# A change to a kernel

A Trainium2 kernel in raw Bass. Each change is traced through the code before it is run; then its result is given, and at the end why.

## The inputs

From the reference program:

~~~python
kernel_name = 'mk_flamingo_gated_d1_seqx_r2_9d30e7'
~~~

The reference program's inputs, by name, type and shape:

~~~text
x: float32 [4, 1024, 1024]
ctx_512: float32 [4, 1024, 256]
g_xattn: float32 [1]
g_ffn: float32 [1]
L0_xattn_W: float32 [1, 512]
L0_xattn_b: float32 [1]
L0_ffn_wg: float32 [1024, 8]
L0_ffn_W: float32 [8, 1024, 1024]
L0_ffn_b: float32 [8, 1024]
~~~

## The kernel

This version passes the check below. Parts that the changes do not touch are left out, as marked.

~~~python
from contextlib import ExitStack
import numpy as np
import concourse.bass as bass
from concourse import mybir
P = 128
F32 = mybir.dt.float32
F32R = mybir.dt.float32r
BF16 = mybir.dt.bfloat16
U32 = mybir.dt.uint32
I32 = mybir.dt.int32
ALU = mybir.AluOpType
ACT = mybir.ActivationFunctionType
AX = mybir.AxisListType
MIX = 0.6
EPS = 1e-5
def build(nc, x, ctx, g_xattn, g_ffn, mix_w, mix_b, wg, W, bias, out):
    B, S, H = x.shape
    D = ctx.shape[2]
    E = W.shape[0]
    N = B * S
    T = N // P
    K = H // P
    DC = D // P
    TB = S // P
    RING = 4
    assert (K, TB, DC) == (8, 8, 2) and T % RING == 0
    SLOTS = (N + E * (P - 1)) // P + 1
    assert SLOTS % RING == 0
    TAB = SLOTS + RING
    HALF = 512
    KH = K // 2
    G = 2 * K
    WP = 4
    NOBODY = 2 * N
    META = 4
    CG = 4
    NCG = T // CG
# ... lines 38 to 40 left out
    x1_rows = nc.dram_tensor("x1_rows", [N, H], F32, kind="Internal").ap()
    x1_t = x1_rows.rearrange("(b p c) h -> b c p h", b=B, c=TB)
    tok_rows = nc.dram_tensor("tok_rows", [N, META], F32, kind="Internal").ap()
    def tile_of(rows, t):
        return rows[bass.ds(t // TB, 1), bass.ds(t % TB, 1)].rearrange("b c p h -> (b c p) h")
    def group_of(rows, g):
        return rows[bass.ds(g // 2, 1), bass.ds(g % 2, 1)].rearrange("b a p h -> (b a p) h")
    w_blocks = W.rearrange("e (j p) h -> e j p h", p=P)
    st = ExitStack()
    with st:
        def sb(name, shape, dt=F32, where=st):
            return where.enter_context(nc.sbuf_tensor(name, shape, dt))
        def sem(name):
            return st.enter_context(nc.semaphore(name))
        ident = sb("ident", [P, P])
        w_raw = sb("w_raw", [P, K, H])
        bias_bc = sb("bias_bc", [P, 2, H])
        meta_gat = sb("meta_gat", [P, RING, META])
        slot_row = sb("slot_row", [P, TAB], U32)
        gather_row = sb("gather_row", [P, RING], U32)
        scatter_row = sb("scatter_row", [P, RING], U32)
        n_filled = sb("n_filled", [1, 1], I32)
        slot_tab = sb("slot_tab", [1, 2, TAB], I32)
        zone1 = ExitStack()
        with zone1:
            x_in = sb("x_in", [P, RING, H], F32, zone1)
            ctx_in = sb("ctx_in", [P, 2, CG * D], F32, zone1)
            ctx_tr = sb("ctx_tr", [P, CG, DC, P], F32, zone1)
            x1_tr = sb("x1_tr", [P, K, P], F32, zone1)
            zone1_end = nc.sbuf_base
        x_gat = sb("x_gat", [P, RING, H])
        xn = sb("xn", [P, H])
        xt_hi = sb("xt_hi", [P, K, P], F32R)
        xt_lo = sb("xt_lo", [P, K, P], F32R)
        res = sb("res", [P, 2, H])
        assert zone1_end <= nc.sbuf_base
        zone2 = ExitStack()
        with zone2:
            sb("even_weights", [P, 2, K, H], F32, zone2)
            tiles_zone = ExitStack()
            with tiles_zone:
                x1 = sb("x1", [P, RING, H], F32, tiles_zone)
                sig = sb("sig", [P, 2, H], F32, tiles_zone)
                sj = sb("sj", [P, 2, P, TB], F32, tiles_zone)
                tiles_end = nc.sbuf_base
            lane_hot = sb("lane_hot", [P, T, P], F32, zone2)
            slot_hot = sb("slot_hot", [P, T, TAB], F32, zone2)
            slot_val = sb("slot_val", [P, T, TAB], F32, zone2)
            sb("gap", [P, (tiles_end - nc.sbuf_base) // 4], F32, zone2)
            def sa(name, shape, dt=F32):
                return sb(name, shape, dt, zone2)
            ones = sa("ones", [P, P])
            ones_bf = sa("ones_bf", [P, P], BF16)
            rank_f = sa("rank_f", [P, P])
            rank_w = sa("rank_w", [P, P], BF16)
            wcol = sa("wcol", [P, 2 * DC])
            wj_bc = sa("wj_bc", [P, DC, P])
            gates = sa("gates", [P, 3])
            th = sa("th", [P, 2])
            c_sig = sa("c_sig", [P, 1])
            c_ln = sa("c_ln", [P, 1])
            half_b = sa("half_b", [P, 1])
            minus_half = sa("minus_half", [P, T])
            wg_sb = sa("wg_sb", [P, K, E])
            wg_mean = sa("wg_mean", [P, E])
            wg_c = sa("wg_c", [P, K, E])
            ln_raw = sa("ln_raw", [P, RING, 2, 6])
            ln_mv = sa("ln_mv", [P, RING, 2])
            ln_rs = sa("ln_rs", [P, RING, 4])
            ln_b = sa("ln_b", [P, RING])
            x1_raw = sa("x1_raw", [P, RING, 2, 6])
            si = sa("si", [P, T])
            mv_ring = sa("mv_ring", [P, RING, 2])
            x1_mv = sa("x1_mv", [P, T, 2])
            iota_lane = sa("iota_lane", [P, P])
            iota_slot = sa("iota_slot", [P, TAB])
            iota_full = sa("iota_full", [P, T])
            iota_pick = sa("iota_pick", [P, E])
            pick = sa("pick", [P, E, T])
            onehot = sa("onehot", [P, E, T], BF16)
            scaled = sa("scaled", [P, E, T])
            upto = sa("upto", [P, E, T])
            place = sa("place", [P, E, T])
            seg = sa("seg", [P, E, T])
            full = sa("full", [P, E, T])
            top = sa("top", [P, T])
            top_pick = sa("top_pick", [P, T])
            esum = sa("esum", [P, T])
            rstd = sa("rstd", [P, T])
            pos = sa("pos", [P, T], I32)
            slot = sa("slot", [P, T], I32)
            lane = sa("lane", [P, T], I32)
            row = sa("row", [P, T])
            tok = sa("tok", [P, T, META])
            n_slots = sa("n_slots", [P, E])
            slot_end = sa("slot_end", [P, E])
            slot_start = sa("slot_start", [P, E])
            first_slot = sa("first_slot", [1, E])
            cmp_a = sa("cmp_a", [1, TAB, E])
            cmp_b = sa("cmp_b", [1, TAB, E])
            tab_f = sa("tab_f", [1, 3, TAB])
            zone2_end = nc.sbuf_base
        wt = sb("wt", [P, 2, 2, K, H], F32R)
        assert zone2_end <= nc.sbuf_base
        bank = [st.enter_context(nc.psum_tensor(f"bank{i}", [P, HALF], F32)) for i in range(8)]
        out_ps = bank[0:2]
        xt_ps = bank[2:4]
        w_ps = bank[4:8]
        ctx_ps, sj_ps, si_ps, mean_ps, lg_ps = bank[0:2], bank[4], bank[5], bank[6], bank[7]
        rank_ps, total_ps = bank[0][:, 0:E * T], bank[0][:, E * T:2 * E * T]
        row_ps = bank[1]
        x_landed = [sem(f"x_landed{r}") for r in range(RING)]
        ctx_landed = [sem(f"ctx_landed{r}") for r in range(2)]
        x1_stored = [sem(f"x1_stored{r}") for r in range(RING)]
        w_landed = [sem(f"w_landed{j}") for j in range(K)]
        row_landed = [sem(f"row_landed{r}") for r in range(RING)]
        row_stored = [sem(f"row_stored{r}") for r in range(2)]
        meta_landed = [sem(f"meta_landed{r}") for r in range(RING)]
        gates_landed = sem("gates_landed")
        wcol_landed = sem("wcol_landed")
        wg_landed = sem("wg_landed")
        bias_landed = sem("bias_landed")
        tok_stored = sem("tok_stored")
        pool_step = sem("pool_step")
        dve_step = sem("dve_step")
        pool_passed = sem("pool_passed")
        dve_passed = sem("dve_passed")
        masks_ready = sem("masks_ready")
        tanh_ready = sem("tanh_ready")
        scales_ready = sem("scales_ready")
        wj_ready = sem("wj_ready")
        mean_ready = sem("mean_ready")
        wgc_ready = sem("wgc_ready")
        ctx_turned = sem("ctx_turned")
        ctx_copied = sem("ctx_copied")
        sj_summed = sem("sj_summed")
        sj_ready = sem("sj_ready")
        sig_ready = sem("sig_ready")
        raw_ready = sem("raw_ready")
        mv_ready = sem("mv_ready")
        lin_ready = sem("lin_ready")
        x1_ready = sem("x1_ready")
        raw1_ready = sem("raw1_ready")
        mv1_ready = sem("mv1_ready")
        mv_kept = sem("mv_kept")
        x1_turned = sem("x1_turned")
        x1_copied = sem("x1_copied")
        logits_ready = sem("logits_ready")
        iotas_ready = sem("iotas_ready")
        onehot_ready = sem("onehot_ready")
        less_max = sem("less_max")
        rstd_ready = sem("rstd_ready")
        scaled_ready = sem("scaled_ready")
        exp_ready = sem("exp_ready")
        gate_ready = sem("gate_ready")
        ranks_ready = sem("ranks_ready")
        slots_ready = sem("slots_ready")
        hot_ready = sem("hot_ready")
        rows_summed = sem("rows_summed")
        rows_ready = sem("rows_ready")
        slots_told = sem("slots_told")
        w_turned = sem("w_turned")
        w_hi_ready = sem("w_hi_ready")
        w_lo_ready = sem("w_lo_ready")
        xn_ready = sem("xn_ready")
        xt_turned = [sem(f"xt_turned{g}") for g in range(2)]
# ... lines 207 to 213 left out
        LAST = T // RING - 1
        CTX_LOOPS = NCG - 2
        Q = T // 4
        W0_FIRST, W0_SECOND = 2, 4
        @block.sync
        def _(sp):
# ... lines 220 to 223 left out
            sp.dma_start(gates[:, 2:3], mix_b.unsqueeze(0).to_broadcast([P, 1])).then_inc(gates_landed, 16)
            with nc.allow_non_contiguous_dma(reason="512 weights, once, as columns"):
                sp.dma_start(wcol[:, :], mix_w.rearrange("a (c p) -> p (a c)", p=P)).then_inc(wcol_landed, 16)
            for r in range(RING):
# ... lines 228 to 230 left out
            sp.dma_start(ctx_in[:, 0, :], group_of(ctx_t, 2)).then_inc(ctx_landed[0], 16)
            def tiles(i, ctx_par=None, more_x=True):
                for r in range(RING):
                    t = RING * i + r
                    sp.wait_ge(x1_ready, t + 1)
                    if more_x:
                        sp.dma_start(x_in[:, r, :], tile_of(x_t, t + RING)).then_inc(x_landed[r], 16)
                    sp.dma_start(tile_of(x1_t, t), x1[:, r, :]).then_inc(x1_stored[r], 16)
                    if r == 0 and ctx_par is not None:
                        sp.wait_ge(ctx_turned, i + 2)
                        sp.dma_start(ctx_in[:, ctx_par, :], group_of(ctx_t, i + 3)).then_inc(ctx_landed[ctx_par], 16)
                    if isinstance(i, int) and i >= LAST - 1:
                        j = RING * (i - LAST + 1) + r
                        sp.dma_start(w_raw[:, j, :], w_blocks[0, j]).then_inc(w_landed[j], 16)
# ... lines 245 to 255 left out
            def load_weights(e):
                for j in range(K):
                    sp.wait_ge(w_turned, G * (e - 1) + 2 * j + 2)
                    sp.dma_start(w_raw[:, j, :], w_blocks[e, j]).then_inc(w_landed[j], 16)
            def load_bias(e):
                sp.wait_ge(w_lo_ready, G * e + 1)
                sp.dma_start(bias_bc[:, bass.ds(e % 2, 1), :].rearrange("p a h -> p (a h)"),
                             bias[bass.ds(e, 1), :].to_broadcast([P, H])).then_inc(bias_landed, 16)
            load_weights(1)
            with sp.Fori(1, E - 1) as e:
# ... lines 266 to 269 left out
        def _(pool):
            steps = [0]
            def link(ins):
                steps[0] += 1
                ins.then_inc(pool_step, 1)
                pool.wait_ge(pool_step, steps[0])
# ... lines 276 to 282 left out
            link(nc.gpsimd.affine_select(out=rank_f[:, :], in_=ones[:, :], compare_op=ALU.is_gt, fill=0.0,
                                         base=0, pattern=[[1, P]], channel_multiplier=-1))
            nc.gpsimd.tensor_scalar(rank_w[:, :], rank_f[:, :], -1.0, None, ALU.add).then_inc(masks_ready, 1)
            pool.wait_ge(scales_ready, 1)
            def settled(done, value):
                pool.wait_ge(done, value)
                pool.sem_inc(pool_passed, 1)
            def linear(t, r):
                first = steps[0] + 5 * t
                settled(mv_ready, t + 1)
                nc.gpsimd.tensor_scalar(ln_rs[:, r, 0:1], ln_mv[:, r, 1:2], EPS, None, ALU.add).then_inc(pool_step, 1)
                settled(pool_step, first + 1)
                nc.gpsimd.tensor_tensor(ln_rs[:, r, 1:2], ln_rs[:, r, 0:1], minus_half[:, 0:1],
# ... lines 296 to 299 left out
                settled(pool_step, first + 3)
                nc.gpsimd.tensor_scalar(ln_rs[:, r, 3:4], ln_rs[:, r, 2:3], 1.0, None, ALU.add).then_inc(pool_step, 1)
                nc.gpsimd.tensor_scalar(ln_b[:, r:r + 1], ln_mv[:, r, 0:1], ln_rs[:, r, 2:3], -1.0,
                                        ALU.mult, ALU.mult).then_inc(pool_step, 1)
# ... lines 304 to 314 left out
            nc.gpsimd.iota(row[:, :].rearrange("p (b c) -> p b c", c=TB), [[S, B], [1, TB]], base=-NOBODY,
                           channel_multiplier=TB, allow_small_or_imprecise_dtypes=True).then_inc(iotas_ready, 1)
            with pool.Fori(0, T // RING) as i:
                for r in range(RING):
# ... lines 319 to 324 left out
            link(nc.gpsimd.tensor_tensor(tok[:, :, 2], x1_mv[:, :, 0], rstd[:, :], ALU.mult))
            nc.gpsimd.tensor_scalar(tok[:, :, 2], tok[:, :, 2], -1.0, None, ALU.mult).then_inc(rstd_ready, 1)
            pool.wait_ge(less_max, 1)
            nc.gpsimd.tensor_tensor(scaled[:, :, :], scaled[:, :, :], rstd[:, :].unsqueeze(1).to_broadcast([P, E, T]),
# ... lines 329 to 337 left out
            def gather(t, r, nth):
                nc.gpsimd.tensor_copy(gather_row[:, r:r + 1], slot_row[:, bass.ds(t, 1)]).then_inc(pool_step, 1)
                settled(pool_step, base + nth + 1)
                nc.gpsimd.indirect_dma_start(
                    out=x_gat[:, r, :], out_offset=None, in_=x1_rows,
                    in_offset=bass.IndirectOffsetOnAxis(ap=gather_row[:, r:r + 1], axis=0),
                    bounds_check=N - 1, oob_is_err=False).then_inc(row_landed[r], 16)
                nc.gpsimd.indirect_dma_start(
                    out=meta_gat[:, r, :], out_offset=None, in_=tok_rows,
                    in_offset=bass.IndirectOffsetOnAxis(ap=gather_row[:, r:r + 1], axis=0),
                    bounds_check=N - 1, oob_is_err=False).then_inc(meta_landed[r], 16)
            def scatter(t, r, nth):
                nc.gpsimd.tensor_copy(scatter_row[:, r:r + 1], slot_row[:, bass.ds(t, 1)]).then_inc(pool_step, 1)
                settled(pool_step, base + nth + 1)
                nc.gpsimd.indirect_dma_start(
                    out=out_rows, out_offset=bass.IndirectOffsetOnAxis(ap=scatter_row[:, r:r + 1], axis=0),
                    in_=res[:, r % 2, :], in_offset=None,
                    bounds_check=N - 1, oob_is_err=False).then_inc(row_stored[r % 2], 16)
            AHEAD = RING - 1
            for r in range(AHEAD):
                gather(r, r, r)
            pool.wait_ge(slots_told, 1)
            with pool.Fori(0, SLOTS // RING) as i:
                for r in range(RING):
                    t = RING * i + r
                    kind = pool.value_load(slot_tab[0:1, 0, bass.ds(t, 1)], min_val=0, max_val=2)
                    with pool.If(kind > 0):
                        settled(res_ready[1], t)
                        gather(t + AHEAD, (r + AHEAD) % RING, AHEAD + 2 * t)
                        pool.wait_ge(res_ready[0], t + 1)
                        settled(res_ready[1], t + 1)
                        scatter(t, r, AHEAD + 2 * t + 1)
                    with pool.Else():
                        pool.nop()
            filled = pool.value_load(n_filled[0:1, 0:1], min_val=E, max_val=SLOTS - 1)
# ... lines 373 to 375 left out
        def _(act):
            act.wait_ge(gates_landed, 48)
            nc.scalar.activation(th[:, :], gates[:, 0:2], ACT.Tanh).then_inc(tanh_ready, 1)
            def ctx_copy(g):
                act.wait_ge(ctx_turned, g + 1)
                for b in range(2):
                    last = nc.scalar.activation(
                        ctx_tr[:, 2 * b:2 * b + 2, :, :].rearrange("p c d n -> p (c d n)"), ctx_ps[b][:, :], ACT.Copy)
                last.then_inc(ctx_copied, 1)
            def sj_copy(g):
                act.wait_ge(sj_summed, g + 1)
                nc.scalar.activation(
                    sj[:, bass.ds((g // 2) % 2, 1), :, bass.ds(CG * (g % 2), CG)].rearrange("p a n c -> p c (a n)"),
                    sj_ps[:, :].rearrange("p (c n) -> p c n", c=CG), ACT.Identity, bias=half_b[:, 0:1])
                nc.scalar.activation(si[:, bass.ds(CG * g, CG)], si_ps[:, 0:CG], ACT.Identity,
                                     bias=half_b[:, 0:1]).then_inc(sj_ready, 1)
            def sigmoid(t, r):
                act.wait_ge(sj_ready, 2 * (t // TB) + 2)
                nc.scalar.activation(
                    sig[:, r % 2, :], sj[:, bass.ds((t // TB) % 2, 1), :, :].rearrange("p a n c -> p (a n c)"),
                    ACT.Sigmoid, bias=si[:, bass.ds(t, 1)]).then_inc(sig_ready, 1)
            act.wait_ge(scales_ready, 1)
            for g in range(2):
                ctx_copy(g)
                sj_copy(g)
            sigmoid(0, 0)
            def tiles(i, more_ctx, last=False):
                for r in range(RING):
                    t = RING * i + r
                    if more_ctx and r == 0:
                        ctx_copy(i + 2)
                    if not (last and r == RING - 1):
                        act.wait_ge(x1_ready, t)
                        sigmoid(t + 1, (r + 1) % RING)
                    if more_ctx and r == 1:
                        sj_copy(i + 2)
                    for g in range(2):
                        act.wait_ge(x1_turned, 2 * t + g + 1)
                        nc.scalar.activation(x1_tr[:, KH * g:KH * (g + 1), :].rearrange("p k n -> p (k n)"),
                                             xt_ps[g][:, :], ACT.Copy).then_inc(x1_copied, 1)
            with act.Fori(0, CTX_LOOPS) as i:
                tiles(i, True)
            for i in range(CTX_LOOPS, LAST):
                tiles(i, False)
            tiles(LAST, False, last=True)
            def cut_high(e, g, par):
                act.wait_ge(w_turned, G * e + g + 1)
                j, kh = g // 2, g % 2
                nc.scalar.activation(
                    wt[:, bass.ds(par, 1), 0, KH * kh:KH * (kh + 1), P * j:P * (j + 1)]
                    .rearrange("p a k o -> p (a k) o"),
                    w_ps[g % WP][:, :].rearrange("p (k o) -> p k o", k=KH), ACT.Copy).then_inc(w_hi_ready, 1)
            def normalise(t, r):
                act.wait_ge(row_landed[r], 16 * ((t - r) // RING + 1))
                act.wait_ge(meta_landed[r], 16 * ((t - r) // RING + 1))
                nc.scalar.activation(xn[:, :], x_gat[:, r, :], ACT.Identity,
                                     bias=meta_gat[:, r, 2:3], scale=meta_gat[:, r, 1:2]).then_inc(xn_ready, 1)
            def xt_high(t, g, first=False):
                act.wait_ge(xt_turned[g], t + 1)
                if not first:
                    act.wait_ge(xt_used if g == 0 else sum_ready[1], t)
                nc.scalar.activation(xt_hi[:, KH * g:KH * (g + 1), :].rearrange("p k n -> p (k n)"),
                                     xt_ps[g][:, :], ACT.Copy).then_inc(xt_hi_ready[g], 1)
            for g in range(WP):
                cut_high(0, g, 0)
            act.wait_ge(scaled_ready, 1)
            nc.scalar.activation(scaled[:, :, :], scaled[:, :, :], ACT.Exp).then_inc(exp_ready, 1)
            for g in range(WP, 12):
# ... lines 444 to 447 left out
            for g in range(2):
                xt_high(0, g, first=True)
            act.wait_ge(slots_told, 1)
            with act.Fori(0, SLOTS // RING) as i:
                for r in range(RING):
                    t = RING * i + r
                    kind = act.value_load(slot_tab[0:1, 0, bass.ds(t, 1)], min_val=0, max_val=2)
                    with act.If(kind > 1):
                        e = act.value_load(slot_tab[0:1, 1, bass.ds(t, 1)], min_val=0, max_val=E - 1)
                        par = act.snap((e + 1) % 2)
                        normalise(t + 1, (r + 1) % RING)
                        for g in range(12):
                            cut_high(e + 1, g, par)
                        xt_high(t + 1, 0)
                        for g in range(12, G):
                            cut_high(e + 1, g, par)
                        xt_high(t + 1, 1)
                    with act.Else():
# ... lines 466 to 473 left out
        def _(dve):
            steps = [0]
            def link(ins):
                steps[0] += 1
                ins.then_inc(dve_step, 1)
                dve.wait_ge(dve_step, steps[0])
            dve.wait_ge(tanh_ready, 1)
            nc.vector.tensor_scalar(c_sig[:, :], th[:, 0:1], MIX, None, ALU.mult)
            nc.vector.tensor_scalar(c_ln[:, :], th[:, 0:1], 1.0 - MIX, None, ALU.mult)
            nc.vector.tensor_scalar(half_b[:, :], gates[:, 2:3], 0.5, None, ALU.mult).then_inc(scales_ready, 1)
            dve.wait_ge(wcol_landed, 16)
            for c in range(DC):
                last = nc.vector.tensor_copy(wj_bc[:, c, :], wcol[:, DC + c:DC + c + 1].to_broadcast([P, P]))
            last.then_inc(wj_ready, 1)
            dve.wait_ge(mean_ready, 1)
            link(nc.vector.tensor_reduce(wg_mean[:, :], mean_ps[:, 0:K * E].rearrange("p (k e) -> p e k", k=K),
# ... lines 490 to 494 left out
            def settled(done, value):
                dve.wait_ge(done, value)
                dve.sem_inc(dve_passed, 1)
            def stats(t, r):
                dve.wait_ge(x_landed[r], 16 * ((t - r) // RING + 1))
                nc.vector.bn_stats(ln_raw[:, r, 0, :], x_in[:, r, 0:HALF])
                nc.vector.bn_stats(ln_raw[:, r, 1, :], x_in[:, r, HALF:H]).then_inc(raw_ready, 1)
            def moments(t, r):
                settled(raw_ready, t + 1)
                nc.vector.bn_aggr(ln_mv[:, r, :], ln_raw[:, r, :, :].rearrange("p a b -> p (a b)")).then_inc(mv_ready, 1)
            def tiles(i, last=False):
                for r in range(RING):
                    t = RING * i + r
                    ahead = not (last and r >= RING - 2)
                    dve.wait_ge(sig_ready, t + 1)
                    dve.wait_ge(lin_ready, t + 1)
                    dve.wait_ge(x1_stored[r], 16 * ((t - r) // RING))
                    nc.vector.scalar_tensor_tensor(out=x1[:, r, :], in0=sig[:, r % 2, :], scalar=c_sig[:, 0:1],
                                                   in1=x_in[:, r, :], op0=ALU.mult, op1=ALU.add).then_inc(x1_ready, 1)
                    if ahead:
                        stats(t + 2, (r + 2) % RING)
                    dve.wait_ge(x1_ready, t + 1)
                    nc.vector.bn_stats(x1_raw[:, r, 0, :], x1[:, r, 0:HALF])
                    nc.vector.bn_stats(x1_raw[:, r, 1, :], x1[:, r, HALF:H]).then_inc(raw1_ready, 1)
                    if ahead:
                        moments(t + 2, (r + 2) % RING)
                    settled(raw1_ready, t + 1)
                    nc.vector.bn_aggr(mv_ring[:, r, :],
                                      x1_raw[:, r, :, :].rearrange("p a b -> p (a b)")).then_inc(mv1_ready, 1)
                dve.wait_ge(mv1_ready, RING * i + RING)
                nc.vector.tensor_copy(x1_mv[:, bass.ds(RING * i, RING), :], mv_ring[:, :, :]).then_inc(mv_kept, 1)
            for t in range(2):
                stats(t, t)
                moments(t, t)
            with dve.Fori(0, LAST) as i:
                tiles(i)
            tiles(LAST, last=True)
            def cut_low(e, g, par):
                dve.wait_ge(w_hi_ready, G * e + g + 1)
                j, kh = g // 2, g % 2
                where = wt[:, bass.ds(par, 1), :, KH * kh:KH * (kh + 1), P * j:P * (j + 1)]
                nc.vector.tensor_tensor(where[:, :, 1].rearrange("p a k o -> p (a k) o"),
                                        w_ps[g % WP][:, :].rearrange("p (k o) -> p k o", k=KH),
                                        where[:, :, 0].rearrange("p a k o -> p (a k) o").bitcast(F32),
                                        ALU.subtract).then_inc(w_lo_ready, 1)
            def mark(ins):
                steps[0] += 1
                ins.then_inc(dve_step, 1)
                return steps[0]
            def after(step):
                dve.wait_ge(dve_step, step)
            def by_token(ap):
                return ap.rearrange("p e t -> p t e")
            def per_token(ap):
                return ap.unsqueeze(1).to_broadcast([P, E, T])
            products = lg_ps[:, 0:E * T].rearrange("p (e t) -> p e t", e=E)
            link(nc.vector.memset(seg[:, :, :], 1.0))
            link(nc.vector.memset(seg[:, :, 0:1], 0.0))
            dve.wait_ge(logits_ready, T)
            link(nc.vector.reduce_max(top[:, :], by_token(products), AX.X))
            link(nc.vector.tensor_tensor(pick[:, :, :], products, per_token(top[:, :]), ALU.is_equal))
            dve.wait_ge(iotas_ready, 1)
            link(nc.vector.tensor_tensor(pick[:, :, :], pick[:, :, :],
                                         iota_pick[:, :].unsqueeze(2).to_broadcast([P, E, T]), ALU.mult))
            link(nc.vector.reduce_max(top_pick[:, :], by_token(pick[:, :, :]), AX.X))
            nc.vector.tensor_tensor(onehot[:, :, :], pick[:, :, :], per_token(top_pick[:, :]),
                                    ALU.is_equal).then_inc(onehot_ready, 1)
            nc.vector.tensor_tensor(scaled[:, :, :], products, per_token(top[:, :]), ALU.subtract).then_inc(less_max, 1)
            for g in range(W0_FIRST):
                cut_low(0, g, 0)
            dve.wait_ge(ranks_ready, 1)
            link(nc.vector.tensor_tensor_scan(upto[:, :, :].rearrange("p e t -> p (e t)"),
                                              seg[:, :, :].rearrange("p e t -> p (e t)"),
                                              total_ps, 0.0, ALU.mult, ALU.add))
            counted = mark(nc.vector.tensor_tensor(full[:, :, :], upto[:, :, T - 1:T].to_broadcast([P, E, T]),
                                                   iota_full[:, :].unsqueeze(1).to_broadcast([P, E, T]), ALU.is_gt))
            placed = mark(nc.vector.tensor_tensor(place[:, :, :], upto[:, :, :],
# ... lines 572 to 580 left out
            link(nc.vector.tensor_tensor(place[:, :, :], place[:, :, :], onehot[:, :, :], ALU.mult))
            with nc.allow_low_precision("whole numbers below 2**13"):
                link(nc.vector.reduce_sum(pos[:, :], by_token(place[:, :, :]), AX.X))
            for r in range(RING):
                dve.wait_ge(x1_stored[r], 16 * (T // RING))
            link(nc.vector.tensor_scalar(slot[:, :], pos[:, :], 7, None, ALU.arith_shift_right))
            nc.vector.tensor_scalar(lane[:, :], pos[:, :], P - 1, None, ALU.bitwise_and).then_inc(slots_ready, 1)
            dve.wait_ge(exp_ready, 1)
            link(nc.vector.reduce_sum(esum[:, :], by_token(scaled[:, :, :]), AX.X))
            link(nc.vector.reciprocal(esum[:, :], esum[:, :]))
            dve.wait_ge(rstd_ready, 1)
            nc.vector.tensor_scalar(tok[:, :, 0], esum[:, :], th[:, 1:2], None, ALU.mult).then_inc(gate_ready, 1)
            link(nc.vector.tensor_tensor(slot_hot[:, :, :], iota_slot[:, :].unsqueeze(1).to_broadcast([P, T, TAB]),
                                         slot[:, :].unsqueeze(2).to_broadcast([P, T, TAB]), ALU.is_equal))
# ... lines 595 to 619 left out
            link(nc.vector.reduce_sum(tab_f[:, 0, :], cmp_a[:, :, :], AX.X))
            nc.vector.tensor_scalar(slot_tab[:, 1, :], tab_f[:, 0, :], -1.0, None, ALU.add).then_inc(slots_told, 1)
            def xt_low(t, g):
                dve.wait_ge(xt_hi_ready[g], t + 1)
                nc.vector.tensor_tensor(xt_lo[:, KH * g:KH * (g + 1), :].rearrange("p k n -> p (k n)"),
                                        xt_ps[g][:, :],
                                        xt_hi[:, KH * g:KH * (g + 1), :].rearrange("p k n -> p (k n)").bitcast(F32),
                                        ALU.subtract).then_inc(xt_ready[g], 1)
            def finish(i, r, t, h, par):
                cols = slice(HALF * h, HALF * (h + 1))
                if h == 0:
                    dve.wait_ge(row_stored[r % 2], 32 * i + 16 * (r // 2))
                dve.wait_ge(sum_ready[h], t + 1)
                nc.vector.tensor_tensor(res[:, r % 2, cols], out_ps[h][:, :],
                                        bias_bc[:, bass.ds(par, 1), cols].rearrange("p a o -> p (a o)"),
                                        ALU.add).then_inc(biased, 1)
                dve.wait_ge(biased, 2 * t + h + 1)
                nc.vector.scalar_tensor_tensor(out=res[:, r % 2, cols], in0=res[:, r % 2, cols],
                                               scalar=meta_gat[:, r, 0:1], in1=x_gat[:, r, cols],
                                               op0=ALU.mult, op1=ALU.add).then_inc(res_ready[h], 1)
            for g in range(W0_SECOND, G):
                cut_low(0, g, 0)
            for g in range(2):
                xt_low(0, g)
            with dve.Fori(0, SLOTS // RING) as i:
                for r in range(RING):
                    t = RING * i + r
                    kind = dve.value_load(slot_tab[0:1, 0, bass.ds(t, 1)], min_val=0, max_val=2)
                    e = dve.value_load(slot_tab[0:1, 1, bass.ds(t, 1)], min_val=0, max_val=E - 1)
                    par = dve.snap(e % 2)
                    with dve.If(kind > 1):
                        nxt = dve.snap((e + 1) % 2)
                        dve.wait_ge(bias_landed, 16 * e + 16)
                        for g in range(8):
                            cut_low(e + 1, g, nxt)
                        finish(i, r, t, 0, par)
                        for g in range(8, 12):
                            cut_low(e + 1, g, nxt)
# ... lines 658 to 660 left out
                        xt_low(t + 1, 1)
                        finish(i, r, t, 1, par)
                    with dve.Else():
                        with dve.If(kind > 0):
                            dve.wait_ge(bias_landed, 16 * e + 16)
                            finish(i, r, t, 0, par)
                            for g in range(2):
                                xt_low(t + 1, g)
                            finish(i, r, t, 1, par)
                        with dve.Else():
                            dve.nop()
                        dve.nop()
        @block.tensor
        def _(pe):
            pe.wait_ge(masks_ready, 1)
            pe.wait_ge(wg_landed, 16)
            nc.tensor.matmul(mean_ps[:, 0:K * E], ones[:, :], wg_sb[:, :, :].rearrange("p k e -> p (k e)"),
                             start=True, stop=True).then_inc(mean_ready, 1)
            pe.wait_ge(wj_ready, 1)
            def turn_context(g, par):
                pe.wait_ge(ctx_landed[par], 16 * ((g - par) // 2 + 1))
                for c in range(CG):
                    for d in range(DC):
                        last = nc.tensor.transpose(ctx_ps[c // 2][:, P * (2 * (c % 2) + d):P * (2 * (c % 2) + d + 1)],
                                                   ctx_in[:, par, D * c + P * d:D * c + P * (d + 1)], ident[:, :])
                last.then_inc(ctx_turned, 1)
            def sum_context(g):
                pe.wait_ge(ctx_copied, g + 1)
                for d in range(DC):
                    nc.tensor.matmul(sj_ps[:, :].rearrange("p (c n) -> p c n", c=CG), wj_bc[:, d, :],
                                     ctx_tr[:, :, d, :], start=(d == 0), stop=(d == DC - 1))
                for c in range(CG):
                    for d in range(DC):
                        last = nc.tensor.matmul(si_ps[:, c:c + 1], ctx_tr[:, c, d, :], wcol[:, d:d + 1],
                                                start=(d == 0), stop=(d == DC - 1))
                last.then_inc(sj_summed, 1)
            for g in range(2):
                turn_context(g, g)
                pe.wait_ge(sj_ready, g)
                sum_context(g)
            pe.wait_ge(wgc_ready, 1)
            def tiles(i, ctx_par=None):
                for r in range(RING):
                    t = RING * i + r
                    if ctx_par is not None and r == 0:
                        turn_context(i + 2, ctx_par)
                    if ctx_par is not None and r == 1:
                        pe.wait_ge(sj_ready, i + 2)
                        sum_context(i + 2)
                    pe.wait_ge(x1_ready, t + 1)
                    for g in range(2):
                        for k in range(KH):
                            last = nc.tensor.transpose(xt_ps[g][:, P * k:P * (k + 1)],
                                                       x1[:, r, P * (KH * g + k):P * (KH * g + k + 1)], ident[:, :])
                        last.then_inc(x1_turned, 1)
                    pe.wait_ge(x1_copied, 2 * t + 2)
                    for k in range(K):
                        last = nc.tensor.matmul(
                            lg_ps[:, 0:E * T].rearrange("p (e t) -> p e t", e=E)[:, :, bass.ds(t, 1)]
                            .rearrange("p e a -> p (e a)"),
                            x1_tr[:, k, :], wg_c[:, k, :], start=(k == 0), stop=(k == K - 1))
                    last.then_inc(logits_ready, 1)
            with pe.Fori(0, CTX_LOOPS // 2) as ii:
                tiles(2 * ii, 0)
                tiles(2 * ii + 1, 1)
            for i in range(CTX_LOOPS, LAST + 1):
                tiles(i)
            def weight_group(e, g):
                j, kh = g // 2, g % 2
                if kh == 0:
                    pe.wait_ge(w_landed[j], 16 * e + 16)
                for k in range(KH):
                    c = KH * kh + k
                    last = nc.tensor.transpose(w_ps[g % WP][:, P * k:P * (k + 1)], w_raw[:, j, P * c:P * (c + 1)],
                                               ident[:, :])
                last.then_inc(w_turned, 1)
            def weight_groups(low, high):
                for g in range(low, high):
                    if g >= WP:
                        pe.wait_ge(w_lo_ready, g - WP + 1)
                    weight_group(0, g)
            pe.wait_ge(sj_ready, NCG)
            weight_groups(0, WP - 1)
            pe.wait_ge(onehot_ready, 1)
            hot = onehot[:, :, :].rearrange("p e t -> p (e t)")
            nc.tensor.matmul(rank_ps, rank_w[:, :], hot, start=True, stop=True)
            nc.tensor.matmul(total_ps, ones_bf[:, :], hot, start=True, stop=True).then_inc(ranks_ready, 1)
            pe.wait_ge(less_max, 1)
            weight_groups(WP - 1, WP + W0_FIRST)
            for q in range(4):
                pe.wait_ge(hot_ready, q + 1)
                for t in range(Q * q, Q * (q + 1)):
                    last = nc.tensor.matmul(row_ps[:, 0:TAB], lane_hot[:, t, :], slot_val[:, t, :],
                                            start=(t == 0), stop=(t == T - 1))
            last.then_inc(rows_summed, 1)
            weight_groups(WP + W0_FIRST, G)
            def turn(t):
                pe.wait_ge(xn_ready, t + 1)
                for g in range(2):
                    for k in range(KH):
                        last = nc.tensor.transpose(xt_ps[g][:, P * k:P * (k + 1)],
                                                   xn[:, P * (KH * g + k):P * (KH * g + k + 1)], ident[:, :])
                    last.then_inc(xt_turned[g], 1)
            def multiply(t, e, par, prepare):
                pe.wait_ge(w_lo_ready, G * e + G)
                for h in range(2):
# ... lines 767 to 769 left out
                    for k in range(K):
                        if h == 0 and k % KH == 0:
                            pe.wait_ge(xt_ready[k // KH], t + 1)
                        for n, (xs, part) in enumerate(((xt_hi, 0), (xt_hi, 1), (xt_lo, 0))):
                            last = nc.tensor.matmul(
                                out_ps[h][:, :], xs[:, k, :],
                                wt[:, bass.ds(par, 1), part, k, HALF * h:HALF * (h + 1)]
                                .rearrange("p a o -> p (a o)"),
                                start=(k == 0 and n == 0), stop=(k == K - 1 and n == 2))
                        if k == K - 1:
                            last.then_inc(sum_ready[h], 1)
                        if h == 1 and k == KH - 1:
                            last.then_inc(xt_used, 1)
                        if prepare:
                            g = K * h + k
# ... lines 785 to 800 left out
def kernel(**inputs):
# ... lines 802 to 806 left out
    for name in names:
        a = np.ascontiguousarray(inputs[name])
        arrays[f"in_{name}"] = a
        args.append(nc.dram_tensor(f"in_{name}", a.shape, mybir.dt.from_np(a.dtype), kind="ExternalInput").ap())
    shape = inputs["x"].shape
    args.append(nc.dram_tensor("out_x", shape, F32, kind="ExternalOutput").ap())
# ... lines 813 to 816 left out
~~~

## The check

Each version is built for the chip and then run in the instruction-level simulator with its race detector on. The run must end, and the outputs must be finite and agree with the reference within bounds. A version can fail by a data race, a semaphore race, a deadlock, NaN or inf, wrong values, a read of memory that it has not written, or a refusal by the build. The simulator fills memory that was never written with NaN and refuses most reads of bytes that still belong to an earlier tile.

## Change 1, to the kernel above

~~~diff
--- before.py
+++ after.py
@@ -66,7 +66,7 @@
             x_in = sb("x_in", [P, RING, H], F32, zone1)
             ctx_in = sb("ctx_in", [P, 2, CG * D], F32, zone1)
             ctx_tr = sb("ctx_tr", [P, CG, DC, P], F32, zone1)
-            x1_tr = sb("x1_tr", [P, K, P], F32, zone1)
+            x1_tr = sb("x1_tr", [P, 2, K, P], F32, zone1)
             zone1_end = nc.sbuf_base
         x_gat = sb("x_gat", [P, RING, H])
         xn = sb("xn", [P, H])
@@ -76,7 +76,9 @@
         assert zone1_end <= nc.sbuf_base
         zone2 = ExitStack()
         with zone2:
-            sb("even_weights", [P, 2, K, H], F32, zone2)
+            even_start = nc.sbuf_base
+            lgt = sb("lgt", [E, T, P], F32, zone2)
+            sb("even_weights", [P, (2 * K * H * 4 - (nc.sbuf_base - even_start)) // 4], F32, zone2)
             tiles_zone = ExitStack()
             with tiles_zone:
                 x1 = sb("x1", [P, RING, H], F32, tiles_zone)
@@ -146,7 +148,7 @@
         out_ps = bank[0:2]
         xt_ps = bank[2:4]
         w_ps = bank[4:8]
-        ctx_ps, sj_ps, si_ps, mean_ps, lg_ps = bank[0:2], bank[4], bank[5], bank[6], bank[7]
+        ctx_ps, sj_ps, lgt_ps, si_ps, mean_ps, lg_ps = bank[0:2], bank[4], bank[5], bank[6], bank[6], bank[7]
         rank_ps, total_ps = bank[0][:, 0:E * T], bank[0][:, E * T:2 * E * T]
         row_ps = bank[1]
         x_landed = [sem(f"x_landed{r}") for r in range(RING)]
@@ -185,6 +187,8 @@
         mv_kept = sem("mv_kept")
         x1_turned = sem("x1_turned")
         x1_copied = sem("x1_copied")
+        lgt_summed = sem("lgt_summed")
+        lgt_copied = sem("lgt_copied")
         logits_ready = sem("logits_ready")
         iotas_ready = sem("iotas_ready")
         onehot_ready = sem("onehot_ready")
@@ -399,25 +403,33 @@
                 ctx_copy(g)
                 sj_copy(g)
             sigmoid(0, 0)
-            def tiles(i, more_ctx, last=False):
+            def lgt_copy(i):
+                act.wait_ge(lgt_summed, RING * i + RING)
+                nc.scalar.activation(lgt[:, bass.ds(RING * i, RING), :].rearrange("e t n -> e (t n)"),
+                                     lgt_ps[0:E, :], ACT.Copy).then_inc(lgt_copied, 1)
+            def tiles(i, more_ctx, first=False, last=False):
                 for r in range(RING):
                     t = RING * i + r
-                    if more_ctx and r == 0:
-                        ctx_copy(i + 2)
                     if not (last and r == RING - 1):
                         act.wait_ge(x1_ready, t)
                         sigmoid(t + 1, (r + 1) % RING)
+                    if r == 0 and not first:
+                        lgt_copy(i - 1)
                     if more_ctx and r == 1:
+                        ctx_copy(i + 2)
+                    if more_ctx and r == 3:
                         sj_copy(i + 2)
                     for g in range(2):
                         act.wait_ge(x1_turned, 2 * t + g + 1)
-                        nc.scalar.activation(x1_tr[:, KH * g:KH * (g + 1), :].rearrange("p k n -> p (k n)"),
+                        nc.scalar.activation(x1_tr[:, r % 2, KH * g:KH * (g + 1), :].rearrange("p k n -> p (k n)"),
                                              xt_ps[g][:, :], ACT.Copy).then_inc(x1_copied, 1)
-            with act.Fori(0, CTX_LOOPS) as i:
+            tiles(0, True, first=True)
+            with act.Fori(1, CTX_LOOPS) as i:
                 tiles(i, True)
             for i in range(CTX_LOOPS, LAST):
                 tiles(i, False)
             tiles(LAST, False, last=True)
+            lgt_copy(LAST)
             def cut_high(e, g, par):
                 act.wait_ge(w_turned, G * e + g + 1)
                 j, kh = g // 2, g % 2
@@ -550,7 +562,7 @@
             products = lg_ps[:, 0:E * T].rearrange("p (e t) -> p e t", e=E)
             link(nc.vector.memset(seg[:, :, :], 1.0))
             link(nc.vector.memset(seg[:, :, 0:1], 0.0))
-            dve.wait_ge(logits_ready, T)
+            dve.wait_ge(logits_ready, T // RING)
             link(nc.vector.reduce_max(top[:, :], by_token(products), AX.X))
             link(nc.vector.tensor_tensor(pick[:, :, :], products, per_token(top[:, :]), ALU.is_equal))
             dve.wait_ge(iotas_ready, 1)
@@ -684,11 +696,12 @@
                         last = nc.tensor.transpose(ctx_ps[c // 2][:, P * (2 * (c % 2) + d):P * (2 * (c % 2) + d + 1)],
                                                    ctx_in[:, par, D * c + P * d:D * c + P * (d + 1)], ident[:, :])
                 last.then_inc(ctx_turned, 1)
-            def sum_context(g):
+            def sum_sj(g):
                 pe.wait_ge(ctx_copied, g + 1)
                 for d in range(DC):
                     nc.tensor.matmul(sj_ps[:, :].rearrange("p (c n) -> p c n", c=CG), wj_bc[:, d, :],
                                      ctx_tr[:, :, d, :], start=(d == 0), stop=(d == DC - 1))
+            def sum_si(g):
                 for c in range(CG):
                     for d in range(DC):
                         last = nc.tensor.matmul(si_ps[:, c:c + 1], ctx_tr[:, c, d, :], wcol[:, d:d + 1],
@@ -697,34 +710,51 @@
             for g in range(2):
                 turn_context(g, g)
                 pe.wait_ge(sj_ready, g)
-                sum_context(g)
+                sum_sj(g)
+                sum_si(g)
             pe.wait_ge(wgc_ready, 1)
-            def tiles(i, ctx_par=None):
+            def router_by_token(i):
+                pe.wait_ge(lgt_copied, i + 1)
+                for r in range(RING):
+                    last = nc.tensor.transpose(
+                        lg_ps[:, 0:E * T].rearrange("p (e t) -> p e t", e=E)[:, :, bass.ds(RING * i + r, 1)]
+                        .rearrange("p e a -> p (e a)"),
+                        lgt[:, bass.ds(RING * i + r, 1), :].rearrange("e a n -> e (a n)"), ident[0:E, 0:E])
+                last.then_inc(logits_ready, 1)
+            def tiles(i, ctx_par=None, first=False):
                 for r in range(RING):
                     t = RING * i + r
-                    if ctx_par is not None and r == 0:
-                        turn_context(i + 2, ctx_par)
-                    if ctx_par is not None and r == 1:
-                        pe.wait_ge(sj_ready, i + 2)
-                        sum_context(i + 2)
                     pe.wait_ge(x1_ready, t + 1)
                     for g in range(2):
                         for k in range(KH):
                             last = nc.tensor.transpose(xt_ps[g][:, P * k:P * (k + 1)],
                                                        x1[:, r, P * (KH * g + k):P * (KH * g + k + 1)], ident[:, :])
                         last.then_inc(x1_turned, 1)
+                    if ctx_par is not None:
+                        if r == 0:
+                            turn_context(i + 2, ctx_par)
+                        if r == 1:
+                            pe.wait_ge(sj_ready, i + 2)
+                            sum_sj(i + 2)
+                        if r == 2:
+                            sum_si(i + 2)
+                    if r == 3 and not first:
+                        router_by_token(i - 1)
+                    if r == 0 and not first:
+                        pe.wait_ge(lgt_copied, i)
                     pe.wait_ge(x1_copied, 2 * t + 2)
                     for k in range(K):
-                        last = nc.tensor.matmul(
-                            lg_ps[:, 0:E * T].rearrange("p (e t) -> p e t", e=E)[:, :, bass.ds(t, 1)]
-                            .rearrange("p e a -> p (e a)"),
-                            x1_tr[:, k, :], wg_c[:, k, :], start=(k == 0), stop=(k == K - 1))
-                    last.then_inc(logits_ready, 1)
-            with pe.Fori(0, CTX_LOOPS // 2) as ii:
+                        last = nc.tensor.matmul(lgt_ps[0:E, P * r:P * (r + 1)], wg_c[:, k, :], x1_tr[:, r % 2, k, :],
+                                                start=(k == 0), stop=(k == K - 1))
+                    last.then_inc(lgt_summed, 1)
+            tiles(0, 0, first=True)
+            tiles(1, 1)
+            with pe.Fori(1, CTX_LOOPS // 2) as ii:
                 tiles(2 * ii, 0)
                 tiles(2 * ii + 1, 1)
             for i in range(CTX_LOOPS, LAST + 1):
                 tiles(i)
+            router_by_token(LAST)
             def weight_group(e, g):
                 j, kh = g // 2, g % 2
                 if kh == 0:
@@ -740,6 +770,7 @@
                         pe.wait_ge(w_lo_ready, g - WP + 1)
                     weight_group(0, g)
             pe.wait_ge(sj_ready, NCG)
+            pe.wait_ge(lgt_copied, T // RING)
             weight_groups(0, WP - 1)
             pe.wait_ge(onehot_ready, 1)
             hot = onehot[:, :, :].rearrange("p e t -> p (e t)")
~~~

### Trace

1. The diff in order.
- `x1_tr` becomes `[P, 2, K, P]`, 8 KiB per partition, in zone1.
- `lgt` `[E, T, P]` takes the front of the `even_weights` space, and the filler shrinks.
- PSUM: `lgt_ps` takes bank 5, and `si_ps` moves to bank 6, where `mean_ps` is.
- New semaphores `lgt_summed` and `lgt_copied`.
- ACT: new `lgt_copy`. `ctx_copy(i + 2)` moves from r=0 to r=1, and `sj_copy(i + 2)` from r=1 to r=3, both after the sigmoid of that r. Iteration 0 is peeled.
- DVE: `logits_ready` is waited to `T // RING`.
- PE: `sum_context` splits into `sum_sj` and `sum_si`. New `router_by_token`. Context work moves after the x1 transposes. Logits matmuls go to `lgt_ps[0:E]`. Two iterations are peeled.
- PE waits `lgt_copied, T // RING` before the weight groups.

2. Space. With H=1024 and D=256, zone1 is x_in 16384 + ctx_in 8192 + ctx_tr 4096 + x1_tr 8192 = 36864 bytes. The following tensors over it are x_gat 16384 + xn 4096 + xt_hi 4096 + xt_lo 4096 + res 8192 = 36864. `assert zone1_end <= nc.sbuf_base` holds with equality. The filler expression keeps `lgt` plus `even_weights` at 64 KiB, so later addresses stay in place.

3. Does `wt` overwrite `lgt` too early? `wt` parity 0 covers the `even_weights` bytes. Its first writer is ACT `cut_high(0, 0, 0)`, behind `w_turned` 1. PE issues `router_by_token(LAST)`, the last reader of `lgt`, before `weight_groups(0, WP - 1)`. The Trainium skill's page "TensorE: Matmul & The Clock Gate" says matmuls complete in program order, so `w_turned` follows those reads. This closes.

4. New operands. The logits matmul has stationary `wg_c[:, k, :]` with E columns and moving `x1_tr[:, r % 2, k, :]` with 128, giving E by 128 in `lgt_ps[0:E, P*r:P*(r+1)]`. Four tiles fill 512 fp32 columns, one bank. Each r finishes its sum before the next start flag, so cleared bits harm no open sum. The transposes take `lgt` on E partitions with `ident[0:E, 0:E]` and give 128 by E. The output shape matches.

5. `lgt_ps` reuse. ACT at i, r=0 runs `lgt_copy(i - 1)`, waiting `lgt_summed` for 4i, the count after tile 4i-1. PE at i, r=0 waits `lgt_copied, i` before overwriting bank 5. For i=1 these are 4 and 1. The final `lgt_copy(LAST)` brings `lgt_copied` to T/4, which PE awaits before weight group 1 writes bank 5. `router_by_token` runs T/4 times, matching the DVE wait.

6. `x1_tr` parity. ACT writes half r%2 for tile t after `x1_turned` 2t+1. PE issued tile t-2's matmuls before those transposes, so in-order completion covers the reuse. This closes.

7. Bank 6 at the start. Who orders the first `si_ps` write after the read of `mean_ps`? PE runs `matmul(mean_ps[:, 0:K * E], ...)` with `mean_ready`, then `pe.wait_ge(wj_ready, 1)`, then `turn_context(0, 0)`, `pe.wait_ge(sj_ready, 0)`, `sum_sj(0)` behind `ctx_copied` 1, and `sum_si(0)`, which writes `si_ps[:, 0:1]` to `si_ps[:, 3:4]`. Columns 0 to 3 of bank 6 are inside `mean_ps[:, 0:K * E]`.
DVE does `last.then_inc(wj_ready, 1)`, then `dve.wait_ge(mean_ready, 1)`, and only then `tensor_reduce(wg_mean[:, :], mean_ps[:, 0:K * E]...)`.

8. Every path into `sum_si(0)` is checked.
- `wj_ready` is raised before the reduce.
- `ctx_copied` comes from ACT, whose waits are `gates_landed`, `scales_ready` (raised by DVE earlier still) and `ctx_turned`.
- `ctx_landed` comes from a DMA load. Some SP lines there are left out, and no printed line ties it to the reduce.
- `sj_ready >= 0` is empty.
- `pe.wait_ge(wgc_ready, 1)`, the wait that would follow the mean's use, comes after both initial groups.

Nothing printed orders DVE's read of columns 0 to 3 before PE's write. In the old code `si_ps` was in bank 5, apart from `mean_ps`, so the late `wgc_ready` wait was harmless. In time the read probably comes first, but no semaphore says so. The Trainium skill's PSUM page also makes a TensorE write and a VectorE read in one bank and quadrant a collision if simultaneous. This is an unordered pair on the same bytes.

9. Context buffers in the loop. `turn_context(i + 2)` at r=0 overwrites `ctx_ps` after PE waited `ctx_copied` i+2 in the preceding `sum_sj(i + 1)`. ACT overwrites `ctx_tr` at r=1 behind `ctx_turned` i+3, which PE raises after `sum_si(i + 1)`. `sum_sj(i + 2)` waits `sj_ready` i+2, from the preceding r=3. These close.

10. Does the later `sj_copy` still come before the sigmoid that needs it? `sigmoid(t)` waits `sj_ready` for `2 * (t // TB) + 2`. `sj_ready` is 2 after the initial groups and 3 after iteration 0's r=3. Iteration 0 r=3 runs `sigmoid(4)`, which needs 2, and passes. Iteration 1 has t=4 to 7. At r=3 the first call is `sigmoid(8, 0)`, needing 2*1+2 = 4. The value is 3. The fourth increment is in `sj_copy(3)`, which stands after that sigmoid on the same ACT stream. ACT waits for its own later instruction. The old code ran `sj_copy(i + 2)` at r=1, so the count was 4 by r=3. This is a certain deadlock at tile 7. A middle odd iteration such as i=3 would need 6 with 5 available, in the same way.

11. The end of the loops matches: ACT runs i=0 peeled then 1 to CTX_LOOPS-1. PE runs 0 and 1 peeled, then pairs from ii=1. No further count disagrees.

12. Two faults stand. The bank 6 pair of step 8 is met at startup, when `sum_si(0)` writes bytes DVE reads without an order; it is unordered on every schedule, and a detector that follows semaphores reports it there. The ACT self-wait of step 10 is equally certain but comes seven tiles later. The forecast is a data race first, with the deadlock as the outcome if the detector judged only by actual time overlap.

Verdict before the run: it fails with a data race (chance of passing: 2 in 100).

### Result

The version was refused by the build.

~~~text
AssertionError: a register-held lhsT / LDWEIGHTS address is not supported with float32 operands
  line 685, in build: @block.tensor
  line 753, in _: tiles(2 * ii, 0)
  line 742, in tiles: router_by_token(i - 1)
  line 719, in router_by_token: last = nc.tensor.transpose(
~~~

## Trying a fix

The build refuses a register-held stationary address on float32 operands. The traceback goes from `tiles(2 * ii, 0)` at line 753 to the transpose at line 719. Its data operand, `lgt[:, bass.ds(RING * i + r, 1), :]`, is the stationary one, and `i` is a register there. For this operand step 4 checked only shapes. A repair can use an address fixed by `r`: a buffer of RING tiles suffices. `router_by_token(i - 1)` precedes tile 4i+3's matmuls, whose `lgt_summed` count 4i+4 gates `lgt_copy(i)`, so reuse is ordered. No other stationary operand added by the change uses a register.

Steps 8 and 10 also stand: `mean_ps` needs a bank written next only after `wgc_ready`, which bank 7 supplies, and `sj_copy(i + 2)` must precede the sigmoid at r=3.

~~~diff
--- before.py
+++ after.py
@@ -78,5 +78,5 @@
         with zone2:
             even_start = nc.sbuf_base
-            lgt = sb("lgt", [E, T, P], F32, zone2)
+            lgt = sb("lgt", [E, RING, P], F32, zone2)
             sb("even_weights", [P, (2 * K * H * 4 - (nc.sbuf_base - even_start)) // 4], F32, zone2)
             tiles_zone = ExitStack()
@@ -149,5 +149,5 @@
         xt_ps = bank[2:4]
         w_ps = bank[4:8]
-        ctx_ps, sj_ps, lgt_ps, si_ps, mean_ps, lg_ps = bank[0:2], bank[4], bank[5], bank[6], bank[6], bank[7]
+        ctx_ps, sj_ps, lgt_ps, si_ps, mean_ps, lg_ps = bank[0:2], bank[4], bank[5], bank[6], bank[7], bank[7]
         rank_ps, total_ps = bank[0][:, 0:E * T], bank[0][:, E * T:2 * E * T]
         row_ps = bank[1]
@@ -406,9 +406,11 @@
             def lgt_copy(i):
                 act.wait_ge(lgt_summed, RING * i + RING)
-                nc.scalar.activation(lgt[:, bass.ds(RING * i, RING), :].rearrange("e t n -> e (t n)"),
+                nc.scalar.activation(lgt[:, :, :].rearrange("e t n -> e (t n)"),
                                      lgt_ps[0:E, :], ACT.Copy).then_inc(lgt_copied, 1)
             def tiles(i, more_ctx, first=False, last=False):
                 for r in range(RING):
                     t = RING * i + r
+                    if more_ctx and r == 3:
+                        sj_copy(i + 2)
                     if not (last and r == RING - 1):
                         act.wait_ge(x1_ready, t)
@@ -418,6 +420,4 @@
                     if more_ctx and r == 1:
                         ctx_copy(i + 2)
-                    if more_ctx and r == 3:
-                        sj_copy(i + 2)
                     for g in range(2):
                         act.wait_ge(x1_turned, 2 * t + g + 1)
@@ -720,5 +720,5 @@
                         lg_ps[:, 0:E * T].rearrange("p (e t) -> p e t", e=E)[:, :, bass.ds(RING * i + r, 1)]
                         .rearrange("p e a -> p (e a)"),
-                        lgt[:, bass.ds(RING * i + r, 1), :].rearrange("e a n -> e (a n)"), ident[0:E, 0:E])
+                        lgt[:, r, :], ident[0:E, 0:E])
                 last.then_inc(logits_ready, 1)
             def tiles(i, ctx_par=None, first=False):
~~~

The transposes now read fixed addresses, and the filler absorbs the smaller `lgt`. Bank 7 is next written by `router_by_token`, behind `wgc_ready`, after the mean's reduce. The moved `sj_copy(i + 2)` needs only PE's `sum_si` at r=2, which needs nothing from ACT's r=3, so no cycle forms; sigmoid 8 then finds 4. The main risks are the single `lgt` buffer, which rests on PE order, and left-out lines around `wgc_ready`. A pass is likely. Chance of passing: 84 in 100.

The patched version passed the check.

The pass confirms that fixed `lgt` addresses cure the fault; the patched version was not run on a chip. One buffer adds no wait, since `lgt_copy` already waited for `lgt_summed`. The moved `sj_copy(i + 2)` gives up the change's order: at r=3 the sigmoid now stands behind `sum_si`. No run tested that hunk or the bank 7 hunk alone, and the latter assumes that the left-out raise of `wgc_ready` follows the reduce.

## Why change 1 failed

The rule is the build's own: the stationary operand of a float32 PE transpose or matmul needs an address known when the kernel is built. Before the change the logits matmul kept to it with `x1_tr[:, k, :]` as stationary operand; the loop register appeared only in the output slice of `lg_ps`, which the rule does not concern. The peeled call `tiles(1, 1)` has a Python integer for `i`, so its `router_by_token(0)` went through.

On a chip. The build refuses this version, so no program exists and nothing reaches a chip.

The trace in hindsight. Step 4 went wrong. It checked the shapes of "The transposes take `lgt` on E partitions with `ident[0:E, 0:E]`" and took a loop-indexed slice for a legal stationary operand. The printed code gave a hint: the kernel's other stationary operands, such as `wj_bc[:, d, :]`, `ctx_in[:, par, ...]` with `par` 0 or 1, and `x1[:, r, ...]` with `r` from a Python range, have fixed addresses even inside `Fori`. Before the change, the register-held slices in the printed PE calls are moving operands or outputs.

Step 12 ranked a data race first and did not weigh a refusal by the build. The findings of steps 7 and 8 on bank 6, and of step 10 on the wait for 4 with the count at 3, were never run by themselves: the build stopped first, and the patched version mends all three at once. Step 10 follows from the printed counts alone; step 8 rests in part on left-out lines. Step 3's conclusion holds for the smaller `lgt` too, since it still lies at the front of the `even_weights` space.

To carry over. When a change puts a float32 operand on the stationary side of a PE transpose or matmul, check that its address does not depend on a register, such as a `Fori` index. A buffer indexed by a Python number keeps it fixed, provided that its reuse is ordered.
